# A change to a kernel

A Trainium2 kernel in raw Bass. Each change is traced through the code before it is run; then its result is given, and at the end why.

## The inputs

From the reference program:

~~~python
kernel_name = 'mk_gnn_preln_d1_gnn_r8_98e71b'
_drawn_inputs = setup_inputs
def setup_inputs(seed: int=0):
    np.random.seed(seed)
    _w = jnp.asarray
    def _rec_inputs():
        import jax
        import jax.numpy as jnp
        _gk = jax.random.key(seed)
        x = -0.0005121 + 1.001 * jax.random.normal(jax.random.fold_in(_gk, 1), (12500, 64), jnp.float32)
        _s = jax.random.randint(jax.random.fold_in(_gk, 2), (100000,), 0, 12500, jnp.int32)
        _d = jax.random.randint(jax.random.fold_in(_gk, 3), (100000,), 0, 12500, jnp.int32)
        _loop = jnp.arange(12500, dtype=jnp.int32)
        src = jnp.concatenate([_s, _d, _loop])
        dst = jnp.concatenate([_d, _s, _loop])
        _o = jnp.argsort(dst, stable=True)
        src = src[_o]
        dst = dst[_o]
        edge_weight1 = jax.random.uniform(jax.random.fold_in(_gk, 12), (212500, 1), jnp.float32, 0.0, 0.999999)
        return (x, src, dst, edge_weight1)
    x, src, dst, edge_weight1 = _rec_inputs()
    def _L0_gnn_setup():
        import jax, jax.numpy as jnp
        import numpy as np
        N_NODES = 6250
        N_EDGES = 100000
        NODE_NF = 64
        HIDDEN_NF = 128
        def _linear_params(key, fan_in, fan_out):
            kw, kb = jax.random.split(key)
            bound = 1.0 / np.sqrt(fan_in)
            W = jax.random.uniform(kw, (fan_in, fan_out), minval=-bound, maxval=bound, dtype=jnp.float32)
            b = jax.random.uniform(kb, (fan_out,), minval=-bound, maxval=bound, dtype=jnp.float32)
            return (W, b)
        key = jax.random.key(seed)
        ks = jax.random.split(key, 8)
        h = jax.random.normal(ks[0], (N_NODES, NODE_NF), dtype=jnp.float32)
        row = jax.random.randint(ks[1], (N_EDGES,), 0, N_NODES)
        col = jax.random.randint(ks[2], (N_EDGES,), 0, N_NODES)
        dist = jax.random.uniform(ks[3], (N_EDGES, 1), dtype=jnp.float32)
        eW1, eb1 = _linear_params(ks[4], 2 * NODE_NF + 1, HIDDEN_NF)
        eW2, eb2 = _linear_params(ks[5], HIDDEN_NF, HIDDEN_NF)
        nW1, nb1 = _linear_params(ks[6], HIDDEN_NF + NODE_NF, HIDDEN_NF)
        nW2, nb2 = _linear_params(ks[7], HIDDEN_NF, NODE_NF)
        return {'h': h, 'row': row, 'col': col, 'dist': dist, 'eW1': eW1, 'eb1': eb1, 'eW2': eW2, 'eb2': eb2, 'nW1': nW1, 'nb1': nb1, 'nW2': nW2, 'nb2': nb2}
    _L0_gnn_all = _L0_gnn_setup()
    _L0_gnn_in = {k: v for k, v in _L0_gnn_all.items() if k in ('eW1', 'eb1', 'eW2', 'eb2', 'nW1', 'nb1', 'nW2', 'nb2')}
    del _L0_gnn_all
    return {'x': x, 'src': src, 'dst': dst, 'edge_weight1': edge_weight1, 'L0_gnn_eW1': _L0_gnn_in['eW1'], 'L0_gnn_eb1': _L0_gnn_in['eb1'], 'L0_gnn_eW2': _L0_gnn_in['eW2'], 'L0_gnn_eb2': _L0_gnn_in['eb2'], 'L0_gnn_nW1': _L0_gnn_in['nW1'], 'L0_gnn_nb1': _L0_gnn_in['nb1'], 'L0_gnn_nW2': _L0_gnn_in['nW2'], 'L0_gnn_nb2': _L0_gnn_in['nb2']}
def setup_inputs(seed=0):
    import zlib
    import numpy as np
    out = dict(_drawn_inputs(seed))
    spreads = {}
    factors = {'edge_weight1': 43.543, 'L0_gnn_eb1': 2.706, 'L0_gnn_nb1': 4.602}
    for name, (base, spread) in spreads.items():
        noise = np.random.default_rng([zlib.crc32(name.encode()), seed]).standard_normal(out[name].shape)
        drawn = base * np.exp(spread * noise) if base else spread * noise
        out[name] = jnp.asarray(drawn.astype(out[name].dtype))
    for name, factor in factors.items():
        out[name] = (out[name] * factor).astype(out[name].dtype)
    return out
~~~

## The kernel

This version passes the check below. Parts that the changes do not touch are left out, as marked.

~~~python
import concourse.bass as bass
from concourse import mybir
from contextlib import ExitStack
N, NF, HF = 12500, 64, 128
E = 212500
P = 128
NB = (N + P - 1) // P
NPAD = NB * P
LAST = N - (NB - 1) * P
NBIN = NB + 1
C = 1664
LASTC = E - (P - 1) * C
GC = 4
SC = 32
NS = C // SC
LR = 2
R = 1 << LR
CHB = ((SC * P + NBIN * (R - 1)) // R + NBIN + P - 1) // P
CH = CHB * P
CW = CHB * R
U = 4
NG = 440
NT = NG * U
TRASH = NT * P // R
SIDE0 = TRASH + NS * CH
CPT = P // R
assert E // R + NB * CPT <= NT * CPT
NFC = N // 512
LASTF = (N - NFC * 512) // 4
assert NFC * 512 + 4 * LASTF == N and NG % 8 == 0
EPS = 1e-5
POSB = 13
ND = 24 - POSB
HC = SC // 2
def ge(eng, sem, val):
    if not isinstance(val, int) or val > 0:
        eng.wait_ge(sem, val)
def gnn(nc, x, src, dst, ew, eW1, eb1, eW2, eb2, nW1, nb1, nW2, nb2, out):
    fp32, bf16, i32, fp16 = mybir.dt.float32, mybir.dt.bfloat16, mybir.dt.int32, mybir.dt.float16
    ALU, ACT, AX = mybir.AluOpType, mybir.ActivationFunctionType, mybir.AxisListType
    ds = bass.ds
    rec_d = nc.dram_tensor("rec_d", (SIDE0 + 4 * P, R * 4), fp32).ap()
    rows_d = rec_d[0:TRASH, :].rearrange("c (r w) -> (c r) w", w=4)
    q_d = nc.dram_tensor("q_d", (NPAD, HF), fp32).ap()
    hT_d = nc.dram_tensor("hT_d", (NF, NPAD + P), fp32).ap()
    u_d = nc.dram_tensor("u_d", (HF, NPAD), fp32).ap()
    with ExitStack() as ctx:
        def sb(name, shape, dt):
            return ctx.enter_context(nc.sbuf_tensor(name, shape, dt))
        def sem(name):
            return ctx.enter_context(nc.semaphore(name))
# ... lines 52 to 59 left out
        LD = sb("LD", [P, ND, P], bf16)
        Um = sb("Um", [P, P], bf16)
        NMI = sb("NMI", [P, P], bf16)
# ... lines 63 to 74 left out
        nb2_bc = sb("nb2_bc", [P, NF], fp32)
        P3all = sb("P3", [P, 3 * NPAD], bf16)
        P3 = [P3all[:, q * NPAD:(q + 1) * NPAD] for q in range(3)]
        XA = P3all[:, 0:2 * NFC * 4 * NF].bitcast(fp32).rearrange("p (c f) -> p c f", f=4 * NF)
        UA = P3all[:, 2 * NFC * 4 * NF:2 * NFC * 4 * NF + 2 * NPAD].bitcast(fp32)
        BIG = sb("BIG", [P, NPAD], fp32)
        AGG = BIG
        def part(a, n):
            return BIG[:, a:a + n]
        VAL = part(0, 2 * C).rearrange("p (c w) -> p c w", w=2)
        SRC = part(2 * C, C).bitcast(i32)
        DST = part(3 * C, C).bitcast(i32)
        AO = [part(2 * C + k * GC * P, GC * P).rearrange("p (c a) -> p c a", a=P) for k in range(4)]
        o1 = 2 * C + 4 * GC * P
        BV = [part(o1 + k * 16 * CW, 16 * CW).rearrange("p (c v b) -> p c v b", v=2, b=CW) for k in range(2)]
        assert o1 + 32 * CW <= 4 * C
        o1 = 4 * C
        OHB = [part(o1 + k * 8 * CW, 8 * CW).rearrange("p (c b) -> p c b", b=CW) for k in range(2)]
        o1 += 16 * CW
        T32 = part(o1, C).bitcast(i32)
        AB = [part(o1 + k * GC * P, GC * P).rearrange("p (c a) -> p c a", a=P) for k in range(2)]
        o1 += 2 * GC * P
        OREC = o1
        REC = [part(o1 + k * CW * 4, CW * 4) for k in range(4)]
        o1 += 16 * CW
        HOT = SC * NBIN
        OHA = part(NPAD - HOT, HOT).bitcast(bf16)
        assert max(o1, 4 * C + 16 * CW + C) <= NPAD - HOT
        OHS = sb("OHS", [P, 2 * HOT], bf16)
        OH = [t.rearrange("p (u b r) -> p u b r", r=4, b=NBIN) for t in (OHA, OHS[:, :])]
        TWv = P3all[:, 0:2 * C].bitcast(fp32)
        BKN, LO = (P3all[:, a * C:(a + 1) * C] for a in (2, 3))
        NH = C // HC
        NQC = 4
        QC = C // NQC
        NF1 = NH // 8
        o1 = 4 * C
        HD = (NBIN + 15) // 16
        PLN = [P3all[:, o1 + j * (HD + 16) * QC:o1 + (j + 1) * (HD + 16) * QC] for j in range(2)]
        OA = [t[:, 0:HD * QC].rearrange("p (c h k) -> p c h k", h=HD, k=4) for t in PLN]
        OB = [t[:, HD * QC:].rearrange("p (l c) -> p l c", c=QC) for t in PLN]
        o1 += 2 * (HD + 16) * QC
        def scratch(rows, cols):
            nonlocal o1
            o1 += 2 * cols
            assert o1 <= 3 * NPAD
            return P3all[0:rows, o1 - 2 * cols:o1].bitcast(fp32)
        SUMS = [scratch(4 * HD, 256).bitcast(fp16) for j in range(2)]
        CNT = scratch(HD, NH * 8).bitcast(fp16).rearrange("p (s l) -> p s l", l=16)
        SPREAD = scratch(HD, 8 * P).bitcast(fp16).rearrange("p (l b) -> p l b", b=P)
        PICK = scratch(4 * HD, 2 * HD).bitcast(fp16)[:, 0:4 * HD]
        BOFF = scratch(HD, P)
        Lf, DM = scratch(P, P), scratch(P, P)
        CN2 = scratch(P, NH).rearrange("p (s j) -> p s j", j=2)
        BT = sb("BT", [1, NT], i32)
        BK = sb("BK", [P, C], bf16)
        IO4 = sb("IO4", [P, NBIN, 4], bf16)
        GA = sb("GA", [P, 4 * U * HF], fp32)
        used = [0]
        def ga(shape, dt):
            o, used[0] = used[0], used[0] + shape[1]
            assert used[0] <= 4 * U * HF
            t = GA[:, o:o + shape[1]]
            return t if dt == fp32 else t.bitcast(dt)
        DG = ga([P, 4 * NBIN], fp32)
# ... lines 140 to 148 left out
        SI = ga([P, NS], fp32)
        IDX = [ga([P, CHB], i32) for k in range(4)]
        cl = ga([P, 8], fp32)
        cli = ga([P, 1], i32)
        POS = [ga([P, 2 * SC], fp32) for k in range(2)]
        AF = [ga([P, 2 * SC], fp32) for k in range(2)]
        AFn = [ga([P, 2 * SC], fp32) for k in range(2)]
        BF = [ga([P, 2 * SC], fp32) for k in range(2)]
        PI = ga([P, 2 * SC], i32)
# ... lines 158 to 162 left out
        CB = 7
        NCH = NB // CB
        XC = [sb(f"XC{j}", [P, CB, NF], fp32) for j in range(2)]
        XM = sb("XM", [P, CB, NF], fp32)
        SQ = sb("SQ", [P, CB, NF], fp32)
        H = [sb(f"H{j}", [P, CB, NF], fp32) for j in range(2)]
# ... lines 169 to 171 left out
        HT = [sb(f"HT{j}", [NF, CB * P], fp32) for j in range(2)]
        QS = [sb(f"QS{j}", [P, CB, HF], fp32) for j in range(2)]
        RS = [sb(f"RS{j}", [P, HF], fp32) for j in range(2)]
        RB = [sb(f"RB{k}", [P, U, 4], fp32) for k in range(8)]
        IX = [sb(f"IX{k}", [P, U], i32) for k in range(8)]
        G = [GA[:, k * HF:(k + 1) * HF] for k in range(4 * U)]
        OHb = [OHS[:, k * 512:(k + 1) * 512].rearrange("p (u a) -> p u a", a=P) for k in range(4)]
        OHT = [OHS[:, 2048 + k * 512:2048 + (k + 1) * 512] for k in range(2)]
        ED = sb("ED", [P, 8 * 512], fp32)
# ... lines 181 to 184 left out
        IOJ = ED[:, 0:CH // 2].bitcast(fp16)
        IR = (NT + 15) // 16
        INI = ED[:, 3072:3072 + IR * 4]
        BV = BV + [ED[:, CH // 2:CH // 2 + 16 * CW].rearrange("p (c v b) -> p c v b", v=2, b=CW)]
        assert 16 * CW <= CH // 2
        DCI = ED[:, CH:CH + CHB]
        IOT = ED[:, 3584:3584 + NG]
        o1 = CH + CHB
        def ed(cols):
            nonlocal o1
            o1 += cols
            assert o1 <= 3072
            return ED[:, o1 - cols:o1]
        SIDE = [ed(R * 4) for k in range(4)]
        XI, SJ, S1, AIX = ed(NS + 1), ed(NS), ed(NS), ed(NS).bitcast(i32)
        ee3 = ed(NS * 3 // 2).bitcast(bf16).rearrange("p (s k) -> p s k", k=3)
        lT = ed(NS)
        MM = ed(CH // 2 + 1).bitcast(bf16)
        MT = ed(256).bitcast(bf16)
        banks = [ctx.enter_context(nc.psum_tensor(f"bk{i}", [P, 512], fp32)) for i in range(8)]
        TPb = [banks[k][:, :].bitcast(bf16)[:, 0:512] for k in range(2)]
        HU = HT[0][:, 0:P]
        US = QS[0][:, 0, :]
        XL = GA[:, 0:4 * NF]
        names = ("hl um uc us fa es sp bt pk oq sm cs rr hc fb cst io w ms ed edc o1 f1 cc lb tl tb df dq m mb o2 p2 tt lbb bi cm vw ps bv a0 ab a1 so mm dd dr up rec a2 ai sd acc ix "
                 "xm sq h t1 ht pq p1 r1 p2c p3 qc fin htd qd ini scat0 scat1 scat2 scat3 "
                 "gt oh st ad tp z1 z2 ap oT of e1 e2 zero var rt hd fz fu fo fd outs one").split()
        s = {n: sem("s_" + n) for n in names}
        s_x = [sem(f"s_x{j}") for j in range(2)]
        s_hq = [sem(f"s_hq{j}") for j in range(2)]
        s_rec = [sem(f"s_rec{k}") for k in range(8)]
        s_g = [sem(f"s_g{k}") for k in range(4 * U)]
        QC3 = 3
        NQ = NFC // QC3 + 1
        assert NFC % QC3 == 0
        s_fx = [sem(f"s_fx{k}") for k in range(NQ)]
        s_fy = [sem(f"s_fy{k}") for k in range(NQ)]
        s_v = sem("s_v")
        NW = 12
        def blocks(g, engine):
            return nc.values_load_multi_w_load_instructions(
                BT[0:1, ds(g * U, U)], engines=[engine], min_val=0, max_val=(NB - 1) * P,
                skip_runtime_bounds_check_because="BT is clipped to them when it is made")[1]
        block = ctx.enter_context(nc.Block())
        NU = 2 * SC // GC
        NR = NS // 2 * NU
        OFF = 2 * NU + 2
        NSLOT = NR + NU
        def step(t):
            a = t - t % 2 * (NU + 1)
            i = a // (2 * NU) * 2 + t % 2
            return (i, a % (2 * NU) // 2) if a >= 0 and i < NS // 2 else None
        when = {x: n for n, x in enumerate(x for x in map(step, range(NSLOT)) if x)}
        def batch(b):
            return b // 8, b % 8 * 2
        LEAD = 2
        def node_steps(parts):
            at = {}
            for q in range(NCH):
                t0 = 28 + 30 * q
                for name, off, f in parts:
                    if off is None:
                        for b in range(CB):
                            at.setdefault(t0 + 10 + 3 * b + name, []).append((f, q, b))
                    else:
                        at.setdefault(t0 + off, []).append((f, q, None))
            return at
        full = (P - 1) * C
        def stage_out(e, q):
            e.wait_ge(s["ht"], 2 * (q + 1))
            e.dma_start(hT_d[:, q * CB * P:(q + 1) * CB * P], HT[q % 2][:, :]).then_inc(s_hq[q % 2], 16)
            if q == NCH - 1:
                e.dma_start(hT_d[:, NPAD:NPAD + P], HT[q % 2][:, 0:P]).then_inc(s_hq[q % 2], 16)
            e.wait_ge(s["qc"], CB * (q + 1))
            e.dma_start(q_d[q * CB * P:(q + 1) * CB * P, :].rearrange("(b p) f -> p b f", p=P),
                        QS[q % 2][:, :, :]).then_inc(s_hq[q % 2], 16)
        def store(e, q):
            e.wait_ge(s["fo"], min(NFC + 1, QC3 * (q + 1)))
            if q < NQ - 1:
                e.dma_start(out[q * QC3 * 512:(q + 1) * QC3 * 512, :].rearrange("(c p j) f -> p c (j f)", p=P, j=4),
                            XA[:, q * QC3:(q + 1) * QC3, :]).then_inc(s["outs"], 16)
            else:
                e.dma_start(out[NFC * 512:N, :].rearrange("(p j) f -> p (j f)", j=4), XL[0:LASTF, :])\
                 .then_inc(s["outs"], 16)
        @block.sync
        def _(e):
            e.wait_ge(s["ms"], 3)
            for t, a, sm in ((SRC, src, s["es"]), (DST, dst, s["ed"])):
                for r0, r1 in ((0, 112), (112, P - 1)):
                    e.dma_start(t[r0:r1, :], a[r0 * C:r1 * C].rearrange("(p c) -> p c", c=C)).then_inc(sm, 16)
                e.dma_start(t[P - 1:P, 0:LASTC], a[full:E].rearrange("(p c) -> p c", c=LASTC)).then_inc(sm, 16)
            e.wait_ge(s["ini"], 1)
            init_d = rec_d[0:16 * IR * P // R, :].rearrange("c (r w) -> (c r) w", w=4)
            for k in range(16):
                e.dma_start(init_d.rearrange("(a p r) w -> a p (r w)", a=16, p=P)[k], INI).then_inc(s["zero"], 16)
            for t, a in ((W1ab[:, 0, :], eW1[0:NF, :]), (W1ab[:, 1, :], eW1[NF:2 * NF, :]),
                         (c_bc[:, :], eW1[2 * NF:2 * NF + 1, :].broadcast_to([P, HF])),
                         (b2_bc[:, :], eb2.rearrange("(a n) -> a n", a=1).broadcast_to([P, HF])),
                         (W2[:, :], eW2), (eb1c[:, :], eb1.rearrange("(n a) -> n a", a=1)),
                         (nb1c[:, :], nb1.rearrange("(n a) -> n a", a=1)),
                         (nW1a[:, :], nW1[0:NF, :]), (nW1b[:, :], nW1[NF:NF + HF, :]), (nW2s[:, :], nW2),
                         (nb2_bc[:, :], nb2.rearrange("(a n) -> a n", a=1).broadcast_to([P, NF]))):
                e.dma_start(t, a).then_inc(s["w"], 16)
            def load_x(t, c0, nb, sm):
                rows = x[c0 * P:min(N, (c0 + nb) * P), :]
                k = rows.shape[0] // P
                e.dma_start(t[:, 0:k, :], rows[0:k * P, :].rearrange("(b p) f -> p b f", p=P)).then_inc(sm, 16)
                if k < nb:
                    e.dma_start(t[0:LAST, k, :], rows[k * P:, :]).then_inc(sm, 16)
            def load_next(q):
                ge(e, s["xm"], q - 1)
                if q == NCH - 1:
                    e.wait_ge(s["ms"], 4)
                load_x(XC[q % 2], q * CB, CB, s_x[q % 2])
            def side(q):
                e.wait_ge(s[f"scat{q % 4}"], 16 * CHB * (q // 4 + 1))
                e.wait_ge(s["acc"], 16 * max(1, q - 2))
                e.dma_start(SIDE[q % 4][0:NB, :], rec_d[SIDE0 + q % 4 * P:SIDE0 + q % 4 * P + NB, :])\
                 .then_inc(s["sd"], 16)
# ... lines 304 to 318 left out
            def load_rec(i, k):
                g = i * 8 + k
                ge(e, s["st"], g - 7)
                ge(e, s["oh"], g - 7)
                e.dma_start(RB[k][:, :, :], rg[:, ds(g, 1), :, :].rearrange("p a u w -> p (a u) w"))\
                 .then_inc(s_rec[k], 16)
# ... lines 325 to 331 left out
            def load_u(q):
                a, b = q * QC3 * 512, min(NPAD, (q + 1) * QC3 * 512)
                e.dma_start(UA[:, a:b], u_d[:, a:b]).then_inc(s_fx[q], 16)
            def load_nodes(q):
                if q < NQ - 1:
                    e.dma_start(XA[:, q * QC3:(q + 1) * QC3, :],
                                x[q * QC3 * 512:(q + 1) * QC3 * 512, :].rearrange("(c p j) f -> p c (j f)", p=P, j=4))\
                     .then_inc(s_fy[q], 16)
                else:
                    e.dma_start(XL[0:LASTF, :], x[NFC * 512:N, :].rearrange("(p j) f -> p (j f)", j=4))\
                     .then_inc(s_fy[q], 16)
# ... lines 343 to 372 left out
            def rowhot(v):
                e.wait_ge(s["ps"], v // NU + 1)
                ge(e, s["so"], v - 3)
                o = v % NU * GC
                e.tensor_scalar(AO[v % 4][:, 0, :], iof[:, :], AF[v // NU % 2][:, o:o + 1], None, ALU.is_equal)\
                 .then_inc(s["a0"], 1)
            def scatter(q, c):
                if c == 0:
                    e.wait_ge(s["rec"], q + 1)
                    if q >= 4:
                        e.wait_ge(s["sd"], 16 * (q - 3))
                else:
                    e.wait_ge(s["a1"], min(NR, 8 * q + 11 + c))
                e.indirect_dma_start(rec_d, bass.IndirectOffsetOnAxis(ap=IDX[q % 4][:, c:c + 1], axis=0),
                                     REC[q % 4][:, c * R * 4:(c + 1) * R * 4], None).then_inc(s[f"scat{q % 4}"], 16)
            def clear():
                e.wait_ge(s["ai"], 1)
                e.indirect_dma_start(rec_d, bass.IndirectOffsetOnAxis(ap=AIX[0:NB, 0:1], axis=0),
                                     SIDE[0][0:NB, :], None).then_inc(s["acc"], 16)
            def join(q):
                e.wait_ge(s["sd"], 16 * (q + 1))
                e.wait_ge(s["acc"], 16 * (q + 1))
                e.indirect_dma_start(rec_d, bass.IndirectOffsetOnAxis(ap=AIX[0:NB, q:q + 1], axis=0),
                                     SIDE[q % 4][0:NB, :], None, compute_op=ALU.add).then_inc(s["acc"], 16)
# ... lines 397 to 408 left out
            def gather(i, k):
                g = i * 8 + k
                for u in range(U):
                    if u == 0:
                        ge(e, s["z1"], g - 3)
                        e.wait_ge(s["ix"], g + 1)
                        e.sem_inc(s["gt"], 1)
                    e.indirect_dma_start(G[k % 4 * U + u], None, q_d,
                                         bass.IndirectOffsetOnAxis(ap=IX[k][:, u:u + 1], axis=0))\
                     .then_inc(s_g[k % 4 * U + u], 16)
# ... lines 419 to 424 left out
        def _(e):
            own = [0]
            def link(ins):
                own[0] += 1
                ins.then_inc(s_v, 1)
                e.wait_ge(s_v, own[0])
            def mark(ins):
                own[0] += 1
                ins.then_inc(s_v, 1)
                return own[0]
# ... lines 435 to 483 left out
            def onehot(b):
                i, u = batch(b)
                c = 4 * (i * NU + u)
                bk = BK[:, c:c + 8].rearrange("p (u b r) -> p u b r", b=1, r=4).broadcast_to([P, 2, NBIN, 4])
                e.tensor_tensor(OH[i % 2][:, u:u + 2, :, :], iota_b, bk, ALU.is_equal).then_inc(s["o2"], 1)
# ... lines 489 to 514 left out
            def block_tiles():
                link(e.tensor_scalar(cli[:, :], XI[:, NS:NS + 1], float(CPT), None, ALU.add))
                link(e.tensor_single_scalar(cli[:, :], cli[:, :], 7 - LR, op=ALU.arith_shift_right))
                link(e.tensor_scalar(cl[:, 4:5], cli[:, :], cl[:, 1:2], None, ALU.mult))
                e.sem_inc(s["tl"], 1)
# ... lines 520 to 536 left out
            def differences():
                e.wait_ge(s["df"], 2)
                link(e.tensor_tensor(dd[:, :], banks[3][:, 0:NS], S1, ALU.subtract))
                for d, t3 in ((dd[:, :], dd3), (S1, ee3)):
                    for k in range(3):
                        link(e.tensor_copy(t3[:, :, k], d))
                        if k < 2:
                            link(e.tensor_tensor(d, d, t3[:, :, k], ALU.subtract))
            def ranks(i, u):
                e.wait_ge(s["p2"], when[i, u] + 1)
                e.tensor_reduce(POS[i % 2].rearrange("p (r u) -> p r u", u=NU)[:, :, u],
                                banks[i % 2][:, 0:4 * NBIN].rearrange("p (b r) -> p r b", r=4),
                                axis=AX.X, op=ALU.max).then_inc(s["tt"], 1)
            def places(i):
                k = i % 2
                e.wait_ge(s["tt"], when[i, NU - 1] + 1)
                link(e.tensor_copy(PI[:, :], POS[k][:, :]))
                e.tensor_scalar(i1[:, :], PI[:, :], LR, P - 1, ALU.arith_shift_right, ALU.bitwise_and)
                e.tensor_scalar(i2[:, :], PI[:, :], (1 << POSB) - (1 << (7 + LR)), 7, ALU.bitwise_and,
                                ALU.arith_shift_right)
                link(e.tensor_single_scalar(i3[:, :], PI[:, :], R - 1, op=ALU.bitwise_and))
                e.tensor_copy(AF[k][:, :], i1[:, :])
                e.tensor_scalar(AFn[k][:, :], i1[:, :], -1.0, None, ALU.mult)
                e.tensor_tensor(BF[k][:, :], i2[:, :], i3[:, :], ALU.add).then_inc(s["ps"], 1)
            def colhot(m):
                k, o = m // (NU // 2) % 2, m % (NU // 2) * 8
                e.wait_ge(s["ps"], m // (NU // 2) + 1)
                link_m[m] = mark(e.tensor_tensor(
                    OHB[m % 2], iof[:, 0:CW].rearrange("p (a w) -> p a w", a=1).broadcast_to([P, 8, CW]),
                    BF[k][:, o:o + 8].rearrange("p (c w) -> p c w", w=1).broadcast_to([P, 8, CW]), ALU.is_equal))
            def colval(m):
                e.wait_ge(s_v, link_m[m])
                e.wait_ge(s["vw"], 1)
                ge(e, s["so"], 2 * (m - 2))
                c = 8 * m
                e.tensor_tensor(BV[m % 3], OHB[m % 2].rearrange("p c (v b) -> p c v b", v=1).broadcast_to([P, 8, 2, CW]),
                                VAL[:, c:c + 8, :].rearrange("p c (v b) -> p c v b", b=1).broadcast_to([P, 8, 2, CW]),
                                ALU.mult).then_inc(s["bv"], 1)
            def rowhot(v):
                e.wait_ge(s["ps"], v // NU + 1)
                ge(e, s["so"], v - 3)
                o = v % NU * GC
                e.tensor_scalar(AO[v % 4][:, 0, :], iof[:, :], AF[v // NU % 2][:, o:o + 1], None, ALU.is_equal)\
                 .then_inc(s["a2"], 1)
            def reached(q):
                ge(e, s["dd"], q)
                e.tensor_scalar(MM[0:NBIN, 2:CH + 2], IOJ[0:NBIN, :], lbT[0:NBIN, q:q + 1], None, ALU.is_ge)\
                 .then_inc(s["mm"], 1)
# ... lines 585 to 600 left out
            def indexed(q):
                k = q % 4
                rec = REC[k].rearrange("p (b w) -> p b w", w=4)
                m0, m2 = marks[q]
                e.wait_ge(s_v, m0)
                e.scalar_tensor_tensor(out=IDX[k][:, :], in0=dsum[:, :], scalar=1.0, in1=DCI,
                                       op0=ALU.mult, op1=ALU.add).then_inc(s["dr"], 1)
                e.wait_ge(s_v, m2)
                e.scalar_tensor_tensor(out=rec[:, :, 1:2], in0=shi[:, :].rearrange("p (b w) -> p b w", w=1),
                                       scalar=-16384.0, in1=pki[:, :].rearrange("p (b w) -> p b w", w=1),
                                       op0=ALU.mult, op1=ALU.add)
                e.tensor_copy(rec[:, :, 0:1], shi[:, :].rearrange("p (b w) -> p b w", w=1)).then_inc(s["rec"], 1)
            def tile_blocks(k, half):
                if half == 0:
                    if k:
                        link(e.tensor_scalar(cl[:, 6:7], cl[:, 6:7], -float(NG), None, ALU.add))
                    e.tensor_scalar(MT[0:NB, 0:NG], IOT[0:NB, :],
                                    cl[0:NB, 6:7], None, ALU.is_ge).then_inc(s["m"], 1)
                else:
                    e.wait_ge(s["mb"], k + 1)
                    link(e.tensor_scalar(BT[0:1, k * NG:(k + 1) * NG], banks[0][0:1, 0:NG],
                                         float(NB - 1), float(HF), ALU.min, ALU.mult))
                    e.sem_inc(s["bt"], 1)
            def bc(t):
                return t.rearrange("p (b f) -> p b f", f=1).broadcast_to([P, CB, NF])
            def norm1(q, _):
                X = XC[q % 2]
                nx = sum(16 * (1 + (r == NCH - 1)) for r in range(q % 2, q + 1, 2))
                e.wait_ge(s_x[q % 2], nx)
                link(e.tensor_reduce(st[:, 0, :], X[:, :, :], axis=AX.X, op=ALU.add))
                link(e.tensor_scalar(st[:, 1, :], st[:, 0, :], 1.0 / NF, None, ALU.mult))
                link(e.tensor_tensor(XM[:, :, :], X[:, :, :], bc(st[:, 1, :]), ALU.subtract))
                e.sem_inc(s["xm"], 1)
                if q == NCH - 3:
                    e.memset(X[:, CB - 1, :], 0.0).then_inc(s["ms"], 1)
                link(e.tensor_tensor(SQ[:, :, :], XM[:, :, :], XM[:, :, :], ALU.mult))
                link(e.tensor_reduce(st[:, 2, :], SQ[:, :, :], axis=AX.X, op=ALU.add))
                e.tensor_scalar(st[:, 2, :], st[:, 2, :], 1.0 / NF, EPS, ALU.mult, ALU.add).then_inc(s["var"], 1)
            def norm2(q, _):
                e.wait_ge(s["rt"], q + 1)
                link(e.reciprocal(st[:, 3, :], st[:, 3, :]))
                link(e.tensor_tensor(XM[:, :, :], XM[:, :, :], bc(st[:, 3, :]), ALU.mult))
                ge(e, s["t1"], q - 1)
                e.tensor_scalar(H[q % 2][:, :, :], XM[:, :, :], 0.0, None, ALU.max).then_inc(s["h"], 1)
            def rest1(q, b):
                B = q * CB + b
                e.wait_ge(s["qc"], B + 1)
                o = HF * B
                e.tensor_tensor(RS[B % 2][:, :], banks[5][:, 0:HF], P3[0][:, o:o + HF],
                                ALU.subtract).then_inc(s["r1"], 1)
            def rest2(q, b):
                B = q * CB + b
                o = HF * B
                e.wait_ge(s["p2c"], B + 1)
                e.tensor_tensor(P3[2][:, o:o + HF], RS[B % 2][:, :],
                                P3[1][:, o:o + HF], ALU.subtract).then_inc(s["p3"], 1)
            node = node_steps(((0, 0, norm1), (0, 4, norm2), (2, None, rest1), (4, None, rest2)))
            link_m, marks = {}, {}
            for t in range(NR + OFF + 4):
                v = t - OFF
                if t < NSLOT and step(t):
                    ranks(*step(t))
                if t == 0:
                    block_tiles()
                elif t == 2:
                    addresses()
                elif t == 4:
                    differences()
                if t % 2 == 0 and t // 2 + LEAD < 4 * NS:
                    onehot(t // 2 + LEAD)
                if t < NSLOT and step(t) and step(t)[1] == NU - 1:
                    places(step(t)[0])
                if v >= -2 and v % 2 == 0 and v + 2 < NR:
                    colval(v // 2 + 1)
                if v >= -1 and v % 4 == 3 and v + 1 < NR:
                    rowhot(v + 1)
                if v >= -3 and v % 2 == 1 and v + 3 < NR:
                    colhot((v + 3) // 2)
                if v >= 8 and v % 8 == 2:
                    records(v // 8 - 1)
                if v >= 8 and v % 8 == 3:
                    indexed(v // 8 - 1)
                if 0 <= v < NR and v % 8 == 1:
                    reached(v // 8)
                if NSLOT < t <= NSLOT + 12 and (t - NSLOT - 1) % 3 < 2:
                    tile_blocks((t - NSLOT - 1) // 3, (t - NSLOT - 1) % 3)
                for f, q, b in node.get(t, ()):
                    f(q, b)
            e.wait_ge(s["w"], 16 * 11)
            cur = b2_bc
            for q in range(3):
                e.tensor_scalar(msk[:, q:q + 1], pidx[:, :], float(q), None, ALU.is_equal)
                link(e.tensor_copy(b2s[:, q, :], cur[:, :]))
                if q < 2:
                    link(e.tensor_tensor(b2r[:, :], cur[:, :], b2s[:, q, :], ALU.subtract))
                    cur = b2r
            for q in range(3):
                link(e.tensor_scalar(b2s[:, q, :], b2s[:, q, :], msk[:, q:q + 1], None, ALU.mult))
            link(e.tensor_tensor(b2s[:, 0, :], b2s[:, 0, :], b2s[:, 1, :], ALU.add))
            link(e.tensor_tensor(b2s[:, 0, :], b2s[:, 0, :], b2s[:, 2, :], ALU.add))
# ... lines 701 to 705 left out
            def build(g, k, n):
                e.wait_ge(s_rec[k], n * 16 + 16)
                ge(e, s["tp"], g - 3)
                ge(e, s["of"], g - 3)
                for u in range(U):
                    ins = e.tensor_scalar(OHb[k % 4][:, u, :], iob[:, :], RB[k][:, u, 0:1],
                                          None, ALU.is_equal)
                ins.then_inc(s["oh"], 1)
            def weigh(i, k):
                for u in range(U):
                    e.wait_ge(s_g[k % 4 * U + u], i * 32 + (k // 4 * 16 + 16))
                    ins = e.scalar_tensor_tensor(out=G[k % 4 * U + u], in0=c_bc[:, :],
                                                 scalar=RB[k][:, u, 2:3],
                                                 in1=G[k % 4 * U + u], op0=ALU.mult, op1=ALU.add)
                ins.then_inc(s["st"], 1)
            def add(g, k):
                e.wait_ge(s["ap"], g + 1)
                vs = blocks(g, mybir.EngineType.DVE)
                for u, v in enumerate(vs):
                    e.wait_ge(s["ad"], g * U + (u + 1))
                    e.tensor_tensor(AGG[:, ds(v, P)], banks[6 + k % 2][:, u * P:(u + 1) * P],
                                    AGG[:, ds(v, P)], ALU.add).then_inc(s["ad"], 1)
            def indices(k, n):
                e.wait_ge(s_rec[k], n * 16 + 16)
                e.tensor_copy(IX[k][:, :], RB[k][:, :, 1]).then_inc(s["ix"], 1)
# ... lines 731 to 754 left out
            def chunk(c):
                return (XA[:, c, :], P) if c < NFC else (XL[0:LASTF, :], LASTF)
            def bias(q):
                e.wait_ge(s_fy[q], 16)
                if q < NQ - 1:
                    t, rows, k = XA[:, q * QC3:(q + 1) * QC3, :].rearrange("p c (j f) -> p (c j) f", f=NF), P, 4 * QC3
                else:
                    t, rows, k = XL[0:LASTF, :].rearrange("p (j f) -> p j f", f=NF), LASTF, 4
                e.tensor_tensor(t, t, nb2_bc[0:rows, :].rearrange("p (a f) -> p a f", a=1).broadcast_to([rows, k, NF]),
                                ALU.add).then_inc(s["fb"], 1)
            def hidden(c):
                w = 512 if c < NFC else 4 * LASTF
                e.wait_ge(s["fz"], c + 1)
                e.wait_ge(s_fx[c // QC3], 16)
                u = UA[:, c * 512:c * 512 + w]
                e.tensor_tensor(u, banks[c % 4][:, 0:w], u, ALU.add).then_inc(s["fa"], 1)
            def finish(c):
                t, rows = chunk(c)
                e.wait_ge(s["fu"], c + 1)
                e.wait_ge(s["fb"], c // QC3 + 1)
                e.tensor_tensor(t, banks[4 + c % 3][0:rows, 0:4 * NF], t, ALU.add).then_inc(s["fo"], 1)
# ... lines 776 to 783 left out
        def _(e):
            e.wait_ge(s["io"], 5)
            def warm():
                e.matmul(banks[7][:, :], ones[:, :],
                         ones[:, :].rearrange("p (a b) -> p a b", a=1).broadcast_to([P, 4, P]), start=True, stop=True)
# ... lines 789 to 807 left out
            def pick(f):
                e.wait_ge(s["sm"], f + 1)
                ge(e, s["cs"], f - 1)
                v = SUMS[f % 2].rearrange("p (a j) -> p a j", j=4)
                for j in range(4):
                    last = e.matmul(banks[4 - f % 2 * 2][0:HD, 0:P], PICK.rearrange("p (h j) -> p j h", j=4)[:, j, :], v[:, :, j],
                                    start=(j == 0), stop=(j == 3))
                last.then_inc(s["rr"], 1)
# ... lines 816 to 841 left out
                        e.matmul(z, NMI[:, :], oh[:, u - 1, :], start=False, stop=False, skip_group_check=True)
                    e.matmul(z, Um[:, :], oh[:, u - 1, :], start=False, stop=False, skip_group_check=True)
                e.matmul(z, LD[:, min(u, ND - 1), :], oh[:, u, :], start=False, stop=(u == NU - 1), skip_group_check=True)\
                 .then_inc(s["p2"], 1)
            def place(v):
                q = v // 8
                if v % 8 == 0:
                    ge(e, s["up"], q - 1)
                e.wait_ge(s["bv"], v // 2 + 1)
                if v % 2 == 0:
                    e.wait_ge(s["a0" if v % 4 else "a2"], v // 4 + 1)
                e.wait_ge(s["a1"], v + 1)
                for k in range(GC):
                    last = e.matmul(banks[2 + q % 2][:, 0:2 * CW], AO[v % 4][:, k, :],
                                    BV[v // 2 % 3][:, v % 2 * GC + k, :, :].rearrange("p v b -> p (v b)"),
                                    start=(v % 8 == 0 and k == 0), stop=(v % 8 == 7 and k == GC - 1))
                last.then_inc(s["so"], 1)
            def chunks(q, half):
                if half == 0:
                    e.wait_ge(s["mm"], q + 1)
                    ge(e, s["dr"], q)
                for m in range(half * (CHB // 2), CHB if half else CHB // 2):
                    z = banks[4][:, 3 * m:3 * m + 3]
                    e.matmul(z, MM[0:NBIN, 2 + m * P:2 + (m + 1) * P], dd3[0:NBIN, q, :], start=True, stop=False)
                    last = e.matmul(z, MM[0:NBIN, 1 + m * P:1 + (m + 1) * P], ee3[0:NBIN, q, :],
                                    start=False, stop=True)
                if half:
                    last.then_inc(s["dd"], 1)
            def flip(q, hb):
                if hb == 0:
                    e.wait_ge(s["w"], 16 * 11)
                    e.wait_ge(s["h"], q + 1)
                    ge(e, s["r1"], CB * q)
                    ge(e, s["qc"], CB * q)
                else:
                    e.wait_ge(s["ht"], 2 * q + 1)
                for b in range(4 * hb, min(CB, 4 * hb + 4)):
                    last = e.matmul(banks[5][0:NF, (b - 4 * hb) * P:(b - 4 * hb + 1) * P],
                                    H[q % 2][:, b, :], identf[:, :], start=True, stop=True)
                last.then_inc(s["t1"] if hb else s["hd"], 1)
            def pq(q, b):
                B = q * CB + b
                e.wait_ge(s["ht"], 2 * (q + 1))
                ge(e, s["r1"], B)
                ge(e, s["qc"], B)
                e.matmul(banks[5][:, 0:2 * HF], HT[q % 2][:, b * P:(b + 1) * P],
                         W1ab[:, :, :].rearrange("p a b -> p (a b)"), start=True, stop=True).then_inc(s["pq"], 1)
            node = node_steps(((0, 6, lambda q, _: flip(q, 0)), (0, 8, lambda q, _: flip(q, 1)), (0, None, pq)))
            for t in range(NR + OFF + 4):
                v = t - OFF
                if t < NSLOT and step(t):
                    ladder(*step(t))
                if t == 1:
                    e.wait_ge(s["tl"], 1)
                    e.matmul(banks[4][:, 0:1], Lf[:, :], cl[:, 4:5], start=True, stop=True).then_inc(s["tb"], 1)
                if t < OFF and step(t):
                    warm()
                    if t <= NU:
                        warm()
                if t == 3:
                    e.wait_ge(s["df"], 1)
                    e.matmul(banks[3][:, 0:NS], DM[:, :], dl[:, :], start=True, stop=True).then_inc(s["df"], 1)
                if 0 <= v - 2 < NR:
                    place(v - 2)
                    warm()
                    if t >= NSLOT:
                        warm()
                        warm()
                if 0 <= v < NR and v % 8 in (4, 5):
                    chunks(v // 8, v % 8 - 4)
                if NSLOT < t <= NSLOT + 12 and (t - NSLOT - 1) % 3 == 0:
                    k = (t - NSLOT - 1) // 3
                    e.wait_ge(s["m"], k + 1)
                    e.matmul(banks[0][0:1, 0:NG], ones[0:NB, 0:1],
                             MT[0:NB, 0:NG],
                             start=True, stop=True).then_inc(s["mb"], 1)
                for f, q, b in node.get(t, ()):
                    f(q, b)
            def mA(g, k):
                e.wait_ge(s["oh"], g + 1)
                ge(e, s["oT"], g - 1)
                tp = TPb[k % 2]
                for u in range(U):
                    last = e.transpose(tp[:, u * P:(u + 1) * P], OHb[k][:, u, :], identb[:, :])
                last.then_inc(s["tp"], 1)
            def mB(g, k):
                vs = blocks(g, mybir.EngineType.PE)
                e.wait_ge(s["oT"], g + 1)
                e.wait_ge(s["st"], g + 1)
                ge(e, s["e1"], g - 1)
                for u, v in enumerate(vs):
                    z = banks[2 + k % 2][:, u * P:(u + 1) * P]
                    e.matmul(z, G[k * U + u], identf[:, :], is_transpose=True, start=True, stop=False)
                    for q in range(3):
                        last = e.matmul(z, P3[q][:, ds(v, HF)], OHT[k % 2][:, u * P:(u + 1) * P],
                                        start=False, stop=(q == 2))
                last.then_inc(s["z1"], 1)
            def mC(g, k):
                e.wait_ge(s["e1"], g + 1)
                ge(e, s["e2"], g - 1)
                z = banks[4 + k % 2]
                e.matmul(z[:, :], ones[:, :], B2[:, :, :].rearrange("p a b -> p (a b)"), start=True, stop=False)
                for u in range(U):
                    last = e.matmul(z[:, u * HF:(u + 1) * HF], E1[k % 2][:, u * P:(u + 1) * P], W2[:, :],
                                    start=False, stop=(u == U - 1))
                last.then_inc(s["z2"], 1)
            def mD(g, k):
                e.wait_ge(s["e2"], g + 1)
                e.wait_ge(s["of"], g + 1)
                ge(e, s["ad"], (g - 1) * U + 1)
                for u in range(U):
                    last = e.matmul(banks[6 + k % 2][:, u * P:(u + 1) * P], E2[k % 2][:, u * HF:(u + 1) * HF],
                                    OHf[k][:, u, :], start=True, stop=True)
                last.then_inc(s["ap"], 1)
            e.wait_ge(s["p3"], NB)
            e.wait_ge(s["qc"], NB)
            e.wait_ge(s["bt"], 4)
            def node_part(i):
                e.wait_ge(s["hl"], i * 16 + 16)
                ge(e, s["uc"], i)
                e.matmul(banks[0][:, 256:256 + P], nW1a[:, :], HU, start=True, stop=True).then_inc(s["um"], 1)
# ... lines 963 to 994 left out
            def inner(c):
                w = 512 if c < NFC else 4 * LASTF
                ge(e, s["fa"], c - 3)
                e.matmul(banks[c % 4][:, 0:w], nW1b[:, :], AGG[:, c * 512:c * 512 + w], start=True, stop=True)\
                 .then_inc(s["fz"], 1)
            def outer(c):
                w, rows = (512, P) if c < NFC else (4 * LASTF, LASTF)
                e.wait_ge(s["fd"], c + 1)
                ge(e, s["fo"], c - 2)
                hid = F1[c % 4][:, 0:w].rearrange("p (n j) -> p j n", j=4)
                for j in range(4):
                    last = e.matmul(banks[4 + c % 3][0:rows, j * NF:(j + 1) * NF], hid[:, j, :],
                                    nW2s[:, :], start=True, stop=True)
                last.then_inc(s["fu"], 1)
# ... lines 1009 to 1014 left out
        def _(e):
            e.wait_ge(s["ms"], 3)
            e.wait_ge(s["es"], 48)
            ewf = ew.rearrange("n a -> (n a)")
            for r0, r1 in ((0, 112), (112, P - 1)):
                e.dma_start(TWv[r0:r1, :], ewf[r0 * C:r1 * C].rearrange("(p c) -> p c", c=C)).then_inc(s["edc"], 16)
            e.dma_start(TWv[P - 1:P, 0:LASTC], ewf[full:E].rearrange("(p c) -> p c", c=LASTC)).then_inc(s["edc"], 16)
            def sums(f):
                e.wait_ge(s["f1"], f + 1)
                ge(e, s["rr"], f - 1)
                e.activation(SUMS[f % 2], banks[(0, 1, 3, 5, 6, 7)[f % 6]][0:4 * HD, :], ACT.Copy).then_inc(s["sm"], 1)
            def cnt(f):
                e.wait_ge(s["rr"], f + 1)
                e.activation(CNT[:, 8 * f:8 * f + 8, :].rearrange("p s l -> p (s l)"), banks[4 - f % 2 * 2][0:HD, 0:P],
                             ACT.Copy).then_inc(s["cs"], 1)
            def base(i):
                e.wait_ge(s["dq"], 1)
                ge(e, s["bi"], i)
                for r in range(4):
                    e.activation(DG[:, :].rearrange("p (b r) -> p b r", r=4)[:, :, r], identf[:, 0:NBIN], ACT.Copy,
                                 scale=lbR[:, 4 * i + r:4 * i + r + 1]).then_inc(s["lbb"], 1)
            def away(v):
                e.wait_ge(s["ps"], v // NU + 1)
                ge(e, s["a1"], v - 1)
                o = v % NU * GC
                for k in range(v % 2 == 0, GC):
                    ins = e.activation(AB[v % 2][:, k, :], iof[:, :], ACT.Abs,
                                       bias=AFn[v // NU % 2][:, o + k:o + k + 1])
                ins.then_inc(s["ab"], 1)
            def rowhot(v):
                e.wait_ge(s["ab"], v + 1)
                ge(e, s["so"], v - 3)
                k = int(v % 2 == 0)
                e.activation(AO[v % 4][:, k:GC, :], AB[v % 2][:, k:GC, :], ACT.Relu, scale=-1.0, bias=onesf[:, 0:1])\
                 .then_inc(s["a1"], 1)
            def root(q, _):
                e.wait_ge(s["var"], q + 1)
                e.activation(st[:, 3, :], st[:, 2, :], ACT.Sqrt).then_inc(s["rt"], 1)
            def tohT(q, hb):
                if hb == 0 and q >= 2:
                    e.wait_ge(s_hq[q % 2], 32 * (q // 2))
                e.wait_ge(s["t1"] if hb else s["hd"], q + 1)
                n = (4 - hb) * P
                if hb == 0:
                    n = 4 * P
                e.activation(HT[q % 2][:, hb * 512:hb * 512 + n], banks[5][0:NF, 0:n], ACT.Copy).then_inc(s["ht"], 1)
            def split1(q, b):
                B = q * CB + b
                o = HF * B
                e.wait_ge(s["pq"], B + 1)
                z = banks[5]
                e.activation(P3[0][:, o:o + HF], z[:, 0:HF], ACT.Copy)
                e.activation(QS[q % 2][:, b, :], z[:, HF:2 * HF], ACT.Copy).then_inc(s["qc"], 1)
            def split2(q, b):
                B = q * CB + b
                o = HF * B
                e.wait_ge(s["r1"], B + 1)
                e.activation(P3[1][:, o:o + HF], RS[B % 2][:, :], ACT.Copy).then_inc(s["p2c"], 1)
            node = node_steps(((0, 2, root), (0, 7, lambda q, _: tohT(q, 0)), (0, 9, lambda q, _: tohT(q, 1)),
                               (1, None, split1), (3, None, split2)))
            for f in range(NF1):
                sums(f)
                if f:
                    cnt(f - 1)
            cnt(NF1 - 1)
            base(0)
            e.wait_ge(s["edc"], 48)
            e.activation(VAL[:, :, 1:2], TWv.rearrange("p (c w) -> p c w", w=1), ACT.Copy).then_inc(s["vw"], 1)
            for t in range(NR + OFF + 4):
                v = t - OFF
                if t % NU == NU - 6 and t < NR - NU:
                    base(t // NU + 1)
                if 0 <= v < NR:
                    away(v)
                if 0 <= v - 1 < NR:
                    rowhot(v - 1)
                for f, q, b in node.get(t, ()):
                    f(q, b)
            def tcopy(g, k):
                e.wait_ge(s["tp"], g + 1)
                ge(e, s["z1"], g - 1)
                e.activation(OHT[k % 2], TPb[k % 2], ACT.Copy).then_inc(s["oT"], 1)
                ge(e, s["ap"], g - 3)
                e.activation(OHf[k], OHb[k], ACT.Copy).then_inc(s["of"], 1)
            def silu1(g, k):
                e.wait_ge(s["z1"], g + 1)
                ge(e, s["z2"], g - 1)
                e.activation(E1[k % 2], banks[2 + k % 2][:, :], ACT.Silu, bias=eb1c[:, :]).then_inc(s["e1"], 1)
            def silu2(g, k):
                e.wait_ge(s["z2"], g + 1)
                ge(e, s["ap"], g - 1)
                e.activation(E2[k % 2], banks[4 + k % 2][:, :], ACT.Silu).then_inc(s["e2"], 1)
            def load_h(i):
                e.dma_start(HU, hT_d[:, ds(i * P, P)]).then_inc(s["hl"], 16)
            def node_part(i):
                e.wait_ge(s["um"], i + 1)
                ge(e, s["us"], i * 16)
                e.activation(US, banks[0][:, 256:256 + P], ACT.Copy).then_inc(s["uc"], 1)
                e.wait_ge(s["uc"], i + 1)
                e.dma_start(u_d[:, ds(i * P, P)], US).then_inc(s["us"], 16)
                load_h(i + 1)
            e.wait_ge(s["w"], 16 * 11)
            e.wait_ge(s_hq[0], 32 * (NCH // 2))
# ... lines 1118 to 1147 left out
_INS = ["x", "src", "dst", "edge_weight1", "L0_gnn_eW1", "L0_gnn_eb1", "L0_gnn_eW2", "L0_gnn_eb2",
        "L0_gnn_nW1", "L0_gnn_nb1", "L0_gnn_nW2", "L0_gnn_nb2"]
def kernel(**inputs):
# ... lines 1151 to 1156 left out
    for name in _INS:
        a = _np.ascontiguousarray(inputs[name])
        arrays[f"in_{name}"] = a
        args.append(nc.dram_tensor(f"in_{name}", a.shape, _mybir.dt.from_np(a.dtype), kind="ExternalInput").ap())
    out = nc.dram_tensor("out_0", (N, NF), _mybir.dt.float32, kind="ExternalOutput").ap()
# ... lines 1162 to 1164 left out
~~~

## The check

Each version is built for the chip and then run in the instruction-level simulator with its race detector on. The run must end, and the outputs must be finite and agree with the reference within bounds. A version can fail by a data race, a semaphore race, a deadlock, NaN or inf, wrong values, a read of memory that it has not written, or a refusal by the build. The simulator fills memory that was never written with NaN and refuses most reads of bytes that still belong to an earlier tile.

## Change 1, to the kernel above

~~~diff
--- before.py
+++ after.py
@@ -241,11 +241,11 @@
         def node_steps(parts):
             at = {}
             for q in range(NCH):
-                t0 = 28 + 30 * q
+                t0 = 26 + 30 * q
                 for name, off, f in parts:
                     if off is None:
                         for b in range(CB):
-                            at.setdefault(t0 + 10 + 3 * b + name, []).append((f, q, b))
+                            at.setdefault(t0 + 12 + 3 * b + name, []).append((f, q, b))
                     else:
                         at.setdefault(t0 + off, []).append((f, q, None))
             return at
@@ -646,7 +646,7 @@
                 B = q * CB + b
                 e.wait_ge(s["qc"], B + 1)
                 o = HF * B
-                e.tensor_tensor(RS[B % 2][:, :], banks[5][:, 0:HF], P3[0][:, o:o + HF],
+                e.tensor_tensor(RS[B % 2][:, :], banks[5][:, B % 2 * 2 * HF:B % 2 * 2 * HF + HF], P3[0][:, o:o + HF],
                                 ALU.subtract).then_inc(s["r1"], 1)
             def rest2(q, b):
                 B = q * CB + b
@@ -654,7 +654,7 @@
                 e.wait_ge(s["p2c"], B + 1)
                 e.tensor_tensor(P3[2][:, o:o + HF], RS[B % 2][:, :],
                                 P3[1][:, o:o + HF], ALU.subtract).then_inc(s["p3"], 1)
-            node = node_steps(((0, 0, norm1), (0, 4, norm2), (2, None, rest1), (4, None, rest2)))
+            node = node_steps(((0, 0, norm1), (0, 4, norm2), (4, None, rest1), (6, None, rest2)))
             link_m, marks = {}, {}
             for t in range(NR + OFF + 4):
                 v = t - OFF
@@ -882,11 +882,11 @@
             def pq(q, b):
                 B = q * CB + b
                 e.wait_ge(s["ht"], 2 * (q + 1))
-                ge(e, s["r1"], B)
-                ge(e, s["qc"], B)
-                e.matmul(banks[5][:, 0:2 * HF], HT[q % 2][:, b * P:(b + 1) * P],
+                ge(e, s["r1"], B - 1)
+                ge(e, s["qc"], B - 1)
+                e.matmul(banks[5][:, B % 2 * 2 * HF:(B % 2 + 1) * 2 * HF], HT[q % 2][:, b * P:(b + 1) * P],
                          W1ab[:, :, :].rearrange("p a b -> p (a b)"), start=True, stop=True).then_inc(s["pq"], 1)
-            node = node_steps(((0, 6, lambda q, _: flip(q, 0)), (0, 8, lambda q, _: flip(q, 1)), (0, None, pq)))
+            node = node_steps(((0, 6, lambda q, _: flip(q, 0)), (0, 9, lambda q, _: flip(q, 1)), (0, None, pq)))
             for t in range(NR + OFF + 4):
                 v = t - OFF
                 if t < NSLOT and step(t):
@@ -1062,7 +1062,7 @@
                 B = q * CB + b
                 o = HF * B
                 e.wait_ge(s["pq"], B + 1)
-                z = banks[5]
+                z = banks[5][:, B % 2 * 2 * HF:(B % 2 + 1) * 2 * HF]
                 e.activation(P3[0][:, o:o + HF], z[:, 0:HF], ACT.Copy)
                 e.activation(QS[q % 2][:, b, :], z[:, HF:2 * HF], ACT.Copy).then_inc(s["qc"], 1)
             def split2(q, b):
@@ -1070,8 +1070,8 @@
                 o = HF * B
                 e.wait_ge(s["r1"], B + 1)
                 e.activation(P3[1][:, o:o + HF], RS[B % 2][:, :], ACT.Copy).then_inc(s["p2c"], 1)
-            node = node_steps(((0, 2, root), (0, 7, lambda q, _: tohT(q, 0)), (0, 9, lambda q, _: tohT(q, 1)),
-                               (1, None, split1), (3, None, split2)))
+            node = node_steps(((0, 2, root), (0, 8, lambda q, _: tohT(q, 0)), (0, 11, lambda q, _: tohT(q, 1)),
+                               (2, None, split1), (5, None, split2)))
             for f in range(NF1):
                 sums(f)
                 if f:
~~~

### Trace

1. The diff, in order.
 - `node_steps`: `t0` goes from 28+30q to 26+30q, and the per-block base from +10 to +12. Per-block items therefore start at 38+30q+3b+name, as before.
 - `rest1`: DVE reads `banks[5]` at columns `B%2*256` to +128.
 - DVE table: `rest1` moves from 2 to 4, `rest2` from 4 to 6.
 - `pq`: the waits on `r1` and `qc` drop from B to B-1, and the PE output is `banks[5]` columns `B%2*256` to +256.
 - PE table: `flip(q,1)` moves from 8 to 9.
 - `split1`: ACT reads the matching half of bank 5.
 - ACT table: `tohT` goes from 7, 9 to 8, 11; `split1` from 1 to 2; `split2` from 3 to 5.

2. Sizes. NB = 98, NCH = 14, C = 1664, NS = 52, NU = 16, NR = 26*16 = 416, OFF = 34, so the loops run t = 0..453. For q = 13, t0 = 416, and the last `rest2` is at 416+12+18+6 = 452. `split2` ends at 451 and `pq` at 446. Every item lies below 454, so no block is dropped and `e.wait_ge(s["p3"], NB)` can reach 98.

3. Column addressing. An even B uses 0..255, an odd B 256..511. The `pq` output is 256 fp32 columns, 1 KiB, inside the 2 KiB bank. `split1` takes z[:,0:128] and z[:,128:256] of the same half, and `rest1` takes the first 128. B = 0, 1 and 97 give starts 0, 256 and 256 on all three engines. The values match. Each `pq` is a single `start=True, stop=True` matmul, so clearing the written-bits of the whole bank harms no open sum: the other half holds finished data, which the clear leaves alone.

4. Does a half get overwritten before it is read? `pq(B)` writes the half last used by B-2. The waits `ge(e, s["r1"], B - 1)` and `ge(e, s["qc"], B - 1)` mean `rest1` and `split1` of blocks 0..B-2 are complete. For B = 2 the value is 1, so block 0 has been read. No byte is overwritten early.

5. Do flips collide with the tail of `pq`? `flip(q,0)` still waits for `r1` and `qc` at CB*q, so all readers of earlier blocks are done before it writes up to 512 columns. `flip(q,1)` waits `ht` at 2q+1, so ACT has drained the first half. `pq(q,0)` waits `ht` at 2(q+1), so both drains are over. In ticks: flip 6, tohT 8, flip 9, tohT 11, pq 12. Each producer precedes its consumer, so no cycle appears here.

6. `RS` reuse. `rest1(B)` is at base+4, `split2(B)` at +5, `rest2(B)` at +6. `rest1(B+2)` at +10 rewrites the same buffer after `rest2(B)`, which waited `p2c` at B+1 and so for the ACT read. DVE's own read in `rest2(B)` comes before `rest1(B+1)`, whose `r1` increment `split2(B+1)` waits for, and `rest2(B+1)` waits `p2c` at B+2 before `rest1(B+2)` rewrites the buffer, so that read is complete too. `QS` and `HT` reuse rests on the `s_hq` wait in `tohT`, unchanged.

7. Is an earlier `norm1` able to stall? It now runs at 26+30q and waits for `XC`, loaded by SP. `load_next(q)` waits `xm` at q-1, given two groups earlier on DVE. The place of `load_next` among SP's `side` calls is in left-out lines, so it stays open; the shift is only two ticks.

8. The bank as a whole. The Trainium skill's page on PSUM says that accesses of two different engines to one bank and quadrant must be kept apart even at disjoint columns, and that a PE write beside a ScalarE or VectorE read collides. So what keeps `pq(B)` away from the readers of B-1 in the other half? Before the change, the waits at B did. Now neither wait covers block B-1.

9. First the DVE reader. `pq(B)` is at tick T and `rest1(B-1)` at T+1. On DVE at T+1, `ranks` waits `p2` from the PE's ladder of tick T+1, which the PE issues after `pq(B)`. The same page says matmuls complete in program order. Where a ladder step exists at that tick, `rest1(B-1)` follows the write of `pq(B)`. NSLOT = 432, so the last group's ticks beyond it lack this cover: T = 434 with `rest1` at 435, for example.

10. Now the ACT reader. `split1(B-1)` is at tick T-1, after that tick's `away` and `rowhot`. Take q = 1, b = 1: B = 8, `pq(8)` at tick 26+30+12+3 = 71, `split1(7)` at ACT tick 70. On the PE at tick 71, v = 37, and `place(35)` waits `a1` at 36, signalled by ACT's `rowhot(35)`. ACT issues `rowhot(v-1)` at tick v, so `rowhot(35)` is at v = 36, which is tick 70, ahead of `split1(7)` in that tick. The wait is satisfied before `split1(7)` starts.

11. Could another edge order that pair? `pq(8)` waits `qc` at 7, met by `split1(6)`, while `split1(7)` raises `qc` to 8. The `r1` wait at 7 is met by `rest1(6)`. `rest1(7)`, the DVE item that needs `qc` at 8, comes at tick 72, later than anything the PE needs for tick 71. In the other direction `split1(7)` waits only `pq` at 8, which is the matmul of block 7. Its preceding `rowhot(35)` waits `so` at 32, work the PE did well before `pq(8)`. Neither direction has an edge.

12. The first pair is B = 0 and 1: `pq(1)` at tick 41 has the wait values 0, which `ge` skips entirely, and `split1(0)` is at ACT tick 40. At PE tick 41, v = 7, `place(5)` needs `a1` at 6, from `rowhot(5)` at ACT tick 40, again ahead of `split1(0)`. So ACT may read columns 0..255 of bank 5 on 128 partitions while the PE writes columns 256..511 of the same quadrants. The pattern repeats for the six later blocks of every group.

13. Is the bank conflict real despite disjoint bytes? The hazard is stated per bank and quadrant, and all four quadrants are shared. The two reading activations follow the `a1` increment directly, and the PE is released by that same increment, so overlap in time is plausible as well as unordered.

14. Weighing. Values, written-bits, `RS` reuse and the flip handshakes all close. Step 7 stays partly open but is unlikely. The fault found is the unordered PE write against the ACT read in bank 5, met first at `pq(1)` against `split1(0)`, with uncovered `rest1` reads past tick 432. The forecast is a PSUM bank conflict reported as a data race; the remaining doubt is whether disjoint halves are judged by byte instead.

Verdict before the run: it fails with a data race (chance of passing: 22 in 100).

### Result

The version failed with a data race.

~~~text
PsumBankConflict: PSUM bank conflict (core 0): PE WRITE(bk5) and the earlier Activation READ(bk5) both use PSUM bank 5, partitions 0-31, and nothing orders them: the earlier instruction is Activation instruction #77 and engine PE is only synchronized with Activation instructions through #75.
Prior Instruction I-18775 : ACT Activation out=[dt.float32@QS0_set:[[896, 128], [1, 128]]] in=[dt.float32@bk5_set+128:[[512, 128], [1, 128]], 0, 1, 0] func=ActivationFunctionType.Copy  update:S[s_qc]++1
Current Instruction I-10449 :  PE Matmult wait:S[s_ht]>=2 out=[dt.float32@bk5_set+256:[[512, 128], [1, 256]]] in=[dt.float32@W1ab_set:[[256, 64], [1, 256]], dt.float32@HT0_set+128:[[896, 64], [1, 128]]] start_tensor_calc=True stop_tensor_calc=True tile_size=(64, 128) tile_position=(0, 0)  update:S[s_pq]++1
~~~

## Trying a fix

Step 12 found this pair: `pq(1)` writes bk5 from column 256 while `split1(0)`, ACT #77, reads column 128; PE is synchronized only through #75. Blocks of different parity are given different banks here, because restoring the waits at B with the new ticks would set `pq(B)` waiting for `rest1(B-1)`, one tick later.

~~~diff
--- before.py
+++ after.py
@@ -647,5 +647,5 @@
                 e.wait_ge(s["qc"], B + 1)
                 o = HF * B
-                e.tensor_tensor(RS[B % 2][:, :], banks[5][:, B % 2 * 2 * HF:B % 2 * 2 * HF + HF], P3[0][:, o:o + HF],
+                e.tensor_tensor(RS[B % 2][:, :], banks[5 + B % 2][:, 0:HF], P3[0][:, o:o + HF],
                                 ALU.subtract).then_inc(s["r1"], 1)
             def rest2(q, b):
@@ -885,5 +885,5 @@
                 ge(e, s["r1"], B - 1)
                 ge(e, s["qc"], B - 1)
-                e.matmul(banks[5][:, B % 2 * 2 * HF:(B % 2 + 1) * 2 * HF], HT[q % 2][:, b * P:(b + 1) * P],
+                e.matmul(banks[5 + B % 2][:, 0:2 * HF], HT[q % 2][:, b * P:(b + 1) * P],
                          W1ab[:, :, :].rearrange("p a b -> p (a b)"), start=True, stop=True).then_inc(s["pq"], 1)
             node = node_steps(((0, 6, lambda q, _: flip(q, 0)), (0, 9, lambda q, _: flip(q, 1)), (0, None, pq)))
@@ -1063,5 +1063,5 @@
                 o = HF * B
                 e.wait_ge(s["pq"], B + 1)
-                z = banks[5][:, B % 2 * 2 * HF:(B % 2 + 1) * 2 * HF]
+                z = banks[5 + B % 2]
                 e.activation(P3[0][:, o:o + HF], z[:, 0:HF], ACT.Copy)
                 e.activation(QS[q % 2][:, b, :], z[:, HF:2 * HF], ACT.Copy).then_inc(s["qc"], 1)
~~~

Odd blocks now use bank 6, and the waits at B-1 cover both readers of the bank's previous block, B-2. Flips stay in bank 5 behind all earlier readers, and `mD` takes bank 6 only after `p3` and `qc` reach NB. The printed code of the tick loop uses bank 6 nowhere else; a left-out line may, and the earlier `norm1` could still upset the left-out load order. Both are unlikely, so a pass is expected. Chance of passing: 83 in 100.

The patched version passed the check.

The run confirms that the pair in bank 5 is gone and that bank 6, despite the left-out lines, and the earlier `norm1` passed the check; the patched version was not run on a chip. The patch cures the fault without added waits and keeps the new ticks and the loosened waits. It gives up only the two halves of one bank, and bank 6 is now taken during the tick loop. No other place to mend shows.

## Why change 1 failed

The rule comes from the Trainium skill's PSUM page: two engines must not use one bank and quadrant at once, even at disjoint columns. Before the change, the waits of `pq` for `r1` and `qc` at B put each write of `banks[5]` after both readers of the block before it.

A chip would be exposed too: the page measures PSUM_COLLISION, status 1004 and wrong read data when such accesses overlap. Overlap of this pair on a chip is not run.

The trace in hindsight. Steps 8 and 12 decided it, and both hold. The result settles the doubt left in step 14, whether disjoint halves are judged by byte: they are judged by bank. Step 7 rested on left-out lines for the place of `load_next`, and the patched version passed with the earlier `norm1`. Step 9 rested on the partly left-out `ladder`; its second exposure, `rest1` at tick 435 beside the `pq` of 434, is likely but not run. That step also sets its bound one tick late: the slots end at tick 431, so `rest1` at tick 432 beside the `pq` of 431 lacks the ladder's cover too. The patched version has neither, since the two blocks of each pair use banks 5 and 6.

To carry over. When a PSUM buffer is doubled and its reuse waits are loosened by one block, check that the two copies lie in different banks or in different 32-partition quadrants, or that a wait still orders the engines. Two column halves of one bank on the same quadrants still need any two engines' accesses ordered, here the PE write against the ScalarE and VectorE reads of the other half.
